# A change to a kernel

A Trainium2 kernel in raw Bass. Each change is traced through the code before it is run; then its result is given, and at the end why.

## The inputs

From the reference program:

~~~python
kernel_name = 'mk_audio_tower_d1_tok_aud1d1024_r4_bf751c'
~~~

The reference program's inputs, by name, type and shape:

~~~text
x: float32 [8, 120000]
L0_tok_W: float32 [256, 80]
L0_tok_b: float32 [256]
L0_tok_ln_gamma: float32 [256]
L0_tok_ln_beta: float32 [256]
L0_attn_Wq: float32 [256, 256]
L0_attn_bq: float32 [256]
L0_attn_Wk: float32 [256, 256]
L0_attn_bk: float32 [256]
L0_attn_Wv: float32 [256, 256]
L0_attn_bv: float32 [256]
L0_attn_Wo: float32 [256, 256]
L0_attn_bo: float32 [256]
L0_ffn_clip_x: float32 [1]
L0_ffn_clip_down: float32 [1]
L0_ffn_w_gate: float32 [704, 256]
L0_ffn_w_up: float32 [704, 256]
L0_ffn_w_down: float32 [256, 704]
~~~

## The kernel

This version passes the check below. Parts that the changes do not touch are left out, as marked.

~~~python
from contextlib import ExitStack
import concourse.bass as bass
from concourse import mybir
F32 = mybir.dt.float32
BF16 = mybir.dt.bfloat16
ALU = mybir.AluOpType
ACT = mybir.ActivationFunctionType
AX = mybir.AxisListType
B, RF, D, H, I = 8, 80, 256, 16, 704
L = 120000 // RF
DH = D // H
P = 128
KB = D // P
T = 125
NT = 4
CH = T * NT
NC = L // CH
NG = B * NC
HB = H // KB
DB = DH // KB
BANK = 512
OFFSETS = [0] + [2 ** k for k in range(L.bit_length()) if 2 ** k < L]
NOFF = len(OFFSETS)
REACH = [sum(off < CH * (c + 1) for off in OFFSETS) for c in range(NC)]
BEFORE = [sum(REACH[:c]) for c in range(NC)]
PER_CLIP = sum(REACH)
PAIRS = [-(-n // 2) for n in REACH]
PAIRS_BEFORE = [sum(PAIRS[:c]) for c in range(NC)]
PAIRS_PER_CLIP = sum(PAIRS)
SUMS_BEFORE = [sum(n // 2 for n in REACH[:c]) for c in range(NC)]
SUMS_PER_CLIP = sum(n // 2 for n in REACH)
QBUF = 3
VBUF = 3
PAD = max(off - CH * c for c in range(NC) for off in OFFSETS[:REACH[c]])
KV = PAD + L
IB = -(-I // P)
ROWS = [min(P, I - P * i) for i in range(IB)]
FULL = I // P
SLOTS = 1 + NOFF
GROUPS = -(-SLOTS // 2)
PARTS = 3
HALVES = (slice(0, 4), slice(4, GROUPS))
RESIDENT = 8
SPILLED = NG - RESIDENT
# ... lines 45 to 47 left out
def later(n):
    return not isinstance(n, int) or n > 0
# ... lines 50 to 52 left out
        b, c, par = b - 1, c + NC, 1 - par
    elif c >= NC:
        b, c, par = b + 1, c - NC, 1 - par
    return None if isinstance(b, int) and not 0 <= b < B else (b, c, par)
def audio_tower(nc, x, tok_w, tok_b, ln_g, ln_b, wq, bq, wk, bk, wv, bv, wo, bo,
# ... lines 58 to 62 left out
    with ctx:
        def sb(name, shape, dt=F32, where=ctx):
            return where.enter_context(nc.sbuf_tensor(name, shape, dt))
        def sem(name):
            return ctx.enter_context(nc.semaphore(name))
        ident = sb("ident", [P, P])
        ident16 = sb("ident16", [P, P], BF16)
        ones = sb("ones", [P, P])
        h2_negmean = sb("h2_negmean", [T, NG * NT])
        h2_rstd = sb("h2_rstd", [T, NG * NT])
        h2_absmax = sb("h2_absmax", [T, NG])
        attention_phase(nc, ctx, sb, sem, ident, ident16, ones, h2_negmean, h2_rstd, h2_absmax, h2_dram,
                        x, tok_w, tok_b, ln_g, ln_b, wq, bq, wk, bk, wv, bv, wo, bo)
        ffn_phase(nc, ctx, sb, sem, ident, ident16, ones, h2_negmean, h2_rstd, h2_absmax, h2_dram,
                  hid_dram, tail_dram, clip_x, clip_down, w_gate, w_up, w_down, out)
def attention_phase(nc, ctx, sb_, sem, ident, ident16, ones, h2_negmean, h2_rstd, h2_absmax, h2_dram,
                    x, tok_w, tok_b, ln_g, ln_b, wq, bq, wk, bk, wv, bv, wo, bo):
    mem = ExitStack()
    with mem:
# ... lines 82 to 113 left out
        vT = sb("vT", [P, 2, KB, KV])
# ... lines 115 to 127 left out
        w3T = sb("w3T", [2 * PARTS * H, GROUPS, NT, P], BF16)
        spread_sel = sb("spread_sel", [2 * PARTS * H, 2, KB, P], BF16)
        wv0 = sb("wv0", [P, KB, CH])
        wvp = sb("wvp", [P, VBUF, 2, KB, CH])
        attnT = sb("attnT", [P, KB, CH])
        xh2 = sb("xh2", [T, NT, D])
        pA = mem.enter_context(nc.psum_tensor("pA", [P, 2, BANK], F32))
        pS = mem.enter_context(nc.psum_tensor("pS", [P, 2, BANK], F32))
# ... lines 136 to 141 stand in the diff
        s_made = sem("head_sum_half_made")
        s_wtr = sem("weights_transposed")
        s_wcp = sem("weights_copied")
        s_x = [sem(f"x_loaded_{c}") for c in range(NC)]
        s_xtr = sem("x_transposed")
# ... lines 147 to 158 left out
        s_hbo = sem("h1_with_bo")
# ... lines 160 to 168 left out
        s_sc = sem("scores_copied")
# ... lines 170 to 189 left out
        s_spread = sem("weights_spread")
        s_wv0 = sem("zero_product_ready")
        s_wv = sem("wv_product")
        s_vsumd = sem("wv_pair_added")
        s_acc = sem("wv_added")
        s_accz = sem("zero_product_added")
        s_at = sem("attention_copied")
        s_wo = sem("wo_product")
        s_h2 = sem("h2_ready")
# ... lines 199 to 205 left out
        with nc.Block() as block:
            @block.sync
            def _(sp):
# ... lines 209 to 224 left out
                def store_h2(b, c, par):
                    g = NC * b + c
                    sp.wait_ge(s_h2, g + 1)
# ... lines 228 to 249 left out
            def _(pe):
# ... lines 251 to 253 left out
                for i, n in enumerate("qkvo"):
                    if later(i - 1):
                        pe.wait_ge(s_wcp, i - 1)
                    bank = (pA, pS, pA, pS)[i]
                    for ob in range(KB):
                        for kb in range(KB):
                            mm = nc.tensor.transpose(bank[:, kb, ob * P:(ob + 1) * P],
                                                     raw_w[n][:, ob, kb * P:(kb + 1) * P], ident[:, :])
                    mm.then_inc(s_wtr, 1)
                for ob in range(KB):
                    mm = nc.tensor.transpose(pW[0:RF, 0, ob * P:(ob + 1) * P], raw_tok[:, ob, :], ident[:, :])
                mm.then_inc(s_wtr, 1)
                for o in range(KB):
                    for kb in range(KB):
                        mm = nc.tensor.matmul(pV[:, 0, 2 * o:2 * o + 2], permute[:, kb, o, :], bias_qk[:, :, kb],
                                              start=(kb == 0), stop=(kb == KB - 1))
                mm.then_inc(s_wtr, 1)
                pe.wait_ge(s_wcp, 6)
                def transpose_x(b, c, par):
                    g = NC * b + c
                    pe.wait_ge(s_x[c], 16 * (b + 1))
                    for t in range(NT):
                        mm = nc.tensor.transpose(pA[0:RF, 0, t * T:(t + 1) * T], x_in[:, c, t, :],
                                                 ident[0:T, 0:T])
                    mm.then_inc(s_xtr, 1)
                def tokenize(b, c, par):
                    g = NC * b + c
                    pe.wait_ge(s_xcp, g + 1)
                    for t in range(NT):
                        mm = nc.tensor.matmul(pA[0:T, t // 2, (t % 2) * D:(t % 2 + 1) * D],
                                              xT[0:RF + 1, t * T:(t + 1) * T], tokT[:, :],
                                              start=True, stop=True)
                    mm.then_inc(s_tok, 1)
                def transpose_xn(b, c, par):
                    g = NC * b + c
                    pe.wait_ge(s_xn, g + 1)
                    for kb in range(KB):
                        for t in range(NT):
                            mm = nc.tensor.transpose(pA[:, kb, t * T:(t + 1) * T],
                                                     xn[:, t, kb * P:(kb + 1) * P], ident[0:T, 0:T])
                    mm.then_inc(s_xntr, 1)
                def project(b, c, par, i):
                    g = NC * b + c
                    n, ob = "kvq"[i // KB], i % KB
                    if i == 0:
                        pe.wait_ge(s_xncp, g + 1)
                    if i >= KB:
                        pe.wait_ge(s_kvq, 6 * g + i - KB + 1)
                    for kb in range(KB):
                        mm = nc.tensor.matmul(pA[:, ob, 0:CH], wT[n][:, kb, ob * P:(ob + 1) * P],
                                              xnT[:, kb, :], start=(kb == 0), stop=(kb == KB - 1))
                    mm.then_inc(s_proj, 1)
                def reduce_scores(b, c, par, o):
                    g = NC * b + c
                    if o == 0 and later(g - 1):
                        pe.wait_ge(s_h2, g - 1)
                    pe.wait_ge(s_qsum, PER_CLIP * b + BEFORE[c] + o + 1)
                    row = 32 * (o % 8 // 2)
                    nc.tensor.matmul(pS[row:row + 32, o // 8, 0:CH], head_sum[:, o % 2, :],
                                     qk[:, (BEFORE[c] + o) % QBUF, 0, :], start=(o % 2 == 0),
                                     stop=(o % 2 == 1 or o == REACH[c] - 1),
                                     tile_position=(0, row)).then_inc(s_red, 1)
                def transpose_scores(b, c, par):
                    g = NC * b + c
                    pe.wait_ge(s_sc, 2 * g + 2)
                    coming = chunk(b, c, par, 2)
                    if coming:
                        pe.wait_ge(s_kvq, 6 * (g + 3))
                    else:
                        pe.wait_ge(s_diff, g)
                    rest = 32 * ((REACH[c] - 8 + 1) // 2)
                    for t in range(NT):
                        nc.tensor.transpose(pT[0:T, t, 0:P], sc[:, 0, t * T:(t + 1) * T], ident[:, :])
                        mm = nc.tensor.transpose(pT[0:T, t, P:P + rest], sc[0:rest, 1, t * T:(t + 1) * T],
                                                 ident[0:rest, 0:rest])
                    mm.then_inc(s_str, 1)
                def transpose_weights(b, c, par):
# ... lines 331 to 338 stand in the diff
                            for t in range(NT):
                                mm = nc.tensor.transpose(p3T[k][0:2 * PARTS * H, s - groups.start, t, 0:T],
# ... lines 341 to 388 stand in the diff
                    if chunk(b, c, par, 1):
                        pe.wait_ge(s_sc, 2 * g + 4)
                    for t in range(NT):
                        for kb in range(KB):
                            mm = nc.tensor.matmul(pS[0:T, t // 2, (t % 2) * D:(t % 2 + 1) * D],
                                                  attnT[:, kb, t * T:(t + 1) * T], wT["o"][:, kb, :],
                                                  start=(kb == 0), stop=(kb == KB - 1))
# ... lines 396 to 409 stand in the diff
                        values(*prev, now, coming)
                        output(*prev)
                    else:
                        transpose_scores(*now)
                        pe.wait_ge(s_diff, 1)
                        transpose_x(*coming)
                        tokenize(*coming)
                for c in range(NC):
# ... lines 418 to 420 left out
                    tokenize(0, c, 0)
                    if c < 2:
                        transpose_xn(0, c, 0)
                        for i in range(3 * KB):
                            project(0, c, 0, i)
                for c in range(NC):
                    slot(0, c, 0)
                with pe.Fori(0, (B - 2) // 2) as i:
                    for u in range(2):
                        for c in range(NC):
                            slot(2 * i + (1 + u), c, 1 - u)
                for c in range(NC):
                    slot(B - 1, c, 1)
# ... lines 434 to 439 left out
            def _(act):
                for i, n in enumerate("qkvo"):
                    act.wait_ge(s_wtr, i + 1)
                    for kb in range(KB):
                        dst, src = wT[n][:, kb, :], (pA, pS, pA, pS)[i][:, kb, 0:D]
# ... lines 445 to 447 left out
                        last = nc.scalar.activation(dst, src, ACT.Copy)
                    last.then_inc(s_wcp, 1)
                act.wait_ge(s_wtr, 5)
                act.wait_ge(s_load, 16 * NLOAD)
                nc.scalar.activation(tokT[0:RF, :], pW[0:RF, 0, 0:D], ACT.Copy).then_inc(s_wcp, 1)
                act.wait_ge(s_wtr, 6)
                biases = pV[:, 0, 0:2 * KB].rearrange("p (o n) -> p o n", n=2)
# ... lines 455 to 464 left out
                def tokenize(b, c, par):
                    g = NC * b + c
                    act.wait_ge(s_tok, g + 1)
                    act.wait_ge(s_shift["tok"], g + 1)
                    if later(g):
                        act.wait_ge(s_h1, g)
                    for t in range(NT):
                        last = nc.scalar.activation(y[:, t, :], pA[0:T, t // 2, (t % 2) * D:(t % 2 + 1) * D],
                                                    ACT.Identity, scale=rstd["tok"][:, t:t + 1],
                                                    bias=shift["tok"][:, t:t + 1])
                    last.then_inc(s_y, 1)
# ... lines 476 to 481 left out
                def normalize(b, c, par):
# ... lines 483 to 487 left out
                    for t in range(NT):
                        last = nc.scalar.activation(xn[:, t, :], h[:, par, NT * c + t, :], ACT.Identity,
                                                    scale=rstd["one"][:, t:t + 1], bias=shift["one"][:, t:t + 1])
                    last.then_inc(s_xn, 1)
                def copy_xn(b, c, par):
                    g = NC * b + c
                    act.wait_ge(s_xntr, g + 1)
                    if later(6 * g):
                        act.wait_ge(s_proj, 6 * g)
                    nc.scalar.activation(xnT[:, :, :], pA[:, :, 0:CH], ACT.Copy).then_inc(s_xncp, 1)
                def project(b, c, par):
                    g = NC * b + c
                    at = slice(PAD + CH * c, PAD + CH * (c + 1))
                    if later(PER_CLIP * (b - 1)):
                        act.wait_ge(s_red, PER_CLIP * (b - 1))
                    for ob in range(KB):
# ... lines 504 to 511 stand in the diff
                        act.wait_ge(s_proj, 6 * g + KB + ob + 1)
                        nc.scalar.activation(vT[:, par, ob, at], pA[:, ob, 0:CH], ACT.Identity,
                                             bias=bias_v[:, ob:ob + 1],
                                             accum_out=vpart[:, par, ob, c:c + 1]).then_inc(s_kvq, 1)
                    if later(PER_CLIP * (b - 1) + BEFORE[c] + REACH[c]):
                        act.wait_ge(s_red, PER_CLIP * (b - 1) + BEFORE[c] + REACH[c])
                    for ob in range(KB):
                        act.wait_ge(s_proj, 6 * g + 2 * KB + ob + 1)
                        nc.scalar.activation(qT[:, ob, CH * c:CH * (c + 1)], pA[:, ob, 0:CH], ACT.Identity,
                                             scale=DH ** -0.5, bias=bias_q[:, ob:ob + 1]).then_inc(s_kvq, 1)
                def copy_scores(b, c, par):
# ... lines 523 to 525 left out
                    n = PER_CLIP * b + BEFORE[c]
                    act.wait_ge(s_red, n + 8)
                    nc.scalar.activation(sc[:, 0, :], pS[:, 0, 0:CH], ACT.Copy).then_inc(s_sc, 1)
                    rest = 32 * ((REACH[c] - 8 + 1) // 2)
                    act.wait_ge(s_red, n + REACH[c])
                    nc.scalar.activation(sc[0:rest, 1, :], pS[0:rest, 1, 0:CH], ACT.Copy).then_inc(s_sc, 1)
                def exps(b, c, par):
                    g = NC * b + c
                    n = REACH[c] * H
# ... lines 535 to 542 left out
                def split_weights(b, c, par, k):
                    g = NC * b + c
                    if k == 0 and later(2 * g):
                        act.wait_ge(s_w3T, 2 * g)
                    ready, done = ((s_wn, s_hi), (s_r1, s_mid), (s_r2, s_lo))[k]
                    act.wait_ge(ready, g + 1)
# ... lines 549 to 556 stand in the diff
                                             p3T[k][0:2 * PARTS * H, 0:groups.stop - groups.start, :, 0:T],
# ... lines 558 to 569 stand in the diff
                    g = NC * b + c
                    act.wait_ge(s_acc, 2 * (PAIRS_PER_CLIP * b + PAIRS_BEFORE[c] + PAIRS[c]))
                    if later(g):
                        act.wait_ge(s_wo, g)
                    nc.scalar.activation(attnT[:, :, :], pV[:, :, 0:CH], ACT.Copy).then_inc(s_at, 1)
                def normalize_h2(b, c, par):
                    g = NC * b + c
                    act.wait_ge(s_shift["two"], g + 1)
                    act.wait_ge(s_h2, g + 1)
                    if later(g):
                        act.wait_ge(s_amax, g)
                    for t in range(NT):
                        last = nc.scalar.activation(xh2[:, t, :], h[:, par, NT * c + t, :], ACT.Identity,
                                                    scale=rstd["two"][:, t:t + 1], bias=shift["two"][:, t:t + 1])
# ... lines 584 to 593 stand in the diff
                    copy_scores(*now)
                    if old:
                        normalize_h2(*old)
# ... lines 597 to 607 stand in the diff
                    if coming:
                        normalize(*coming)
                for c in range(NC):
                    copy_x(0, c, 0)
                    tokenize(0, c, 0)
                    gelu(0, c, 0, 0)
                    normalize(0, c, 0)
                    if c < 2:
                        copy_xn(0, c, 0)
                        project(0, c, 0)
                for c in range(NC):
                    slot(0, c, 0, 0)
                with act.Fori(0, (B - 2) // 2) as i:
                    for u in range(2):
                        for c in range(NC):
                            slot(2 * i + (1 + u), c, 1 - u, i + 1)
                for c in range(NC):
                    slot(B - 1, c, 1, B // 2)
# ... lines 626 to 632 left out
            def _(dve):
# ... lines 634 to 637 left out
                nc.vector.memset(vT[:, :, :, 0:PAD], 0.0).then_inc(s_zero, 1)
                dve.wait_ge(s_load, 16 * NLOAD)
                dve.wait_ge(s_zero, 2)
                def moments(n, g, src):
                    for t in range(NT):
                        last = nc.vector.bn_stats(stats[n][:, t, :], src(t))
                    last.then_inc(s_stat[n], 1)
# ... lines 645 to 652 left out
                    nc.vector.tensor_scalar(negmean[n][:, :], pair[n][:, :, 0], -0.5, None, ALU.mult)
                    nc.vector.tensor_scalar(within[n][:, :], pair[n][:, :, 1], 1.0 / D, LN_EPS, ALU.mult, ALU.add)
                    nc.vector.scalar_tensor_tensor(between[n][:, :], apart[n][:, :], 0.25, apart[n][:, :],
                                                   ALU.mult, ALU.mult).then_inc(s_mv[n], 1)
# ... lines 657 to 659 left out
                def tokenize(b, c, par):
                    g = NC * b + c
                    dve.wait_ge(s_tok, g + 1)
                    moments("tok", g, lambda t: pA[0:T, t // 2, (t % 2) * D:(t % 2 + 1) * D])
                def scale_rows(b, c, par):
                    g = NC * b + c
                    def rows(v):
                        return v[:, :].unsqueeze(1).to_broadcast([T, NT, D])
                    dve.wait_ge(s_y, g + 1)
                    nc.vector.tensor_tensor(y[:, :, :], y[:, :, :], rows(gamma), ALU.mult).then_inc(s_yg, 1)
                    dve.wait_ge(s_yg, g + 1)
                    nc.vector.tensor_tensor(y[:, :, :], y[:, :, :], rows(beta), ALU.add).then_inc(s_yb, 1)
# ... lines 672 to 675 left out
                def sum_values(b, par):
                    dve.wait_ge(s_kvq, 6 * NC * (b + 1))
                    if later(2 * NC * (b - 1)):
                        dve.wait_ge(s_wv0, 2 * NC * (b - 1))
                    nc.vector.tensor_reduce(vsum[:, par, :], vpart[:, par, :, :], AX.X, ALU.add).then_inc(s_vsum, 1)
                def product(b, c, par, o):
                    g = NC * b + c
                    n = PER_CLIP * b + BEFORE[c] + o
# ... lines 684 to 686 left out
                        dve.wait_ge(s_red, n + 1 - QBUF)
                    at = PAD + CH * c - OFFSETS[o]
                    nc.vector.tensor_tensor(qk[:, n_buf(c, o), :, :], qT[:, :, CH * c:CH * (c + 1)],
                                            kT[:, par, :, at:at + CH], ALU.mult).then_inc(s_qk, 1)
                def n_buf(c, o):
# ... lines 692 to 698 stand in the diff
                        back = VBUF if k >= VBUF else k + had - (had - 1 - (had - 1 - k) % VBUF)
                        n = PAIRS_PER_CLIP * b + (PAIRS_BEFORE[c] + k + 1 - back)
# ... lines 701 to 710 stand in the diff
                    dve.wait_ge(s_str, g + 1)
                    tile = pT[0:T, :, 0:n * H]
                    if later(g):
                        dve.wait_ge(s_exp0, g)
                    nc.vector.tensor_reduce(top[:, :, :], tile.rearrange("p t (o h) -> p t h o", h=H),
# ... lines 716 to 725 left out
                def softmax_sum(b, c, par):
                    g = NC * b + c
                    n = REACH[c]
# ... lines 729 to 732 left out
                    nc.vector.scalar_tensor_tensor(denom[:, :, :], e0[:, :, :], float(L - n), esum[:, :, :],
                                                   ALU.mult, ALU.add).then_inc(s_den, 1)
# ... lines 735 to 740 left out
                def residual(b, c, par):
# ... lines 742 to 745 left out
                    nc.vector.tensor_tensor(rows, pS[0:T, :, :].rearrange("p a (t d) -> p (a t) d", t=2), rows,
                                            ALU.add).then_inc(s_h2, 1)
                def moments_h2(b, c, par):
                    g = NC * b + c
                    dve.wait_ge(s_h2, g + 1)
# ... lines 751 to 760 left out
                def slot(b, c, par):
                    now, prev, old, coming = (chunk(b, c, par, n) for n in (0, -1, -2, 3))
                    if old:
                        residual(*old)
                    for o in range(REACH[c]):
                        product(*now, o)
                        if old and o == 4:
                            moments_h2(*old)
                    for o in range(REACH[prev[1]] if prev else 0):
# ... lines 770 to 785 stand in the diff
                        normalize(*coming)
                    if c == 0:
                        sum_values(b, par)
                for c in range(NC):
                    tokenize(0, c, 0)
                    scale_rows(0, c, 0)
                    normalize(0, c, 0)
                for c in range(NC):
                    slot(0, c, 0)
                with dve.Fori(0, (B - 2) // 2) as i:
                    for u in range(2):
                        for c in range(NC):
                            slot(2 * i + (1 + u), c, 1 - u)
                for c in range(NC):
                    slot(B - 1, c, 1)
# ... lines 801 to 803 left out
                for o in range(REACH[-1]):
# ... lines 805 to 810 left out
            def _(pool):
                nc.gpsimd.memset(ident[:, :], 0.0).then_inc(s_const, 1)
# ... lines 813 to 815 left out
                nc.gpsimd.affine_select(out=ident[:, :], in_=ident[:, :], compare_op=ALU.not_equal, fill=1.0,
# ... lines 817 to 830 left out
                nc.gpsimd.memset(spread_sel[:, :, :, :], 0.0).then_inc(s_sel, 1)
                for k in range(PARTS):
                    pool.wait_ge(s_sel, k + 1)
                    v = spread_sel[:, :, :, :].rearrange("p a k (h d) -> p a k h d", h=HB)
# ... lines 835 to 837 left out
                nc.gpsimd.tensor_copy(ident16[:, :], ident[:, :]).then_inc(s_sel, 1)
# ... lines 839 to 841 left out
                def rstds(n, g):
# ... lines 843 to 851 left out
                    nc.gpsimd.tensor_tensor(shift[n][:, :], negmean[n][:, :], rstd[n][:, :], ALU.mult
                                            ).then_inc(s_shift[n], 1)
                def add_blocks(b, c, par, o):
                    pool.wait_ge(s_qk, PER_CLIP * b + BEFORE[c] + o + 1)
                    buf = (BEFORE[c] + o) % QBUF
# ... lines 857 to 863 stand in the diff
                    g = NC * b + c
                    pool.wait_ge(s_xn, g + 1)
                    part = h[:, par, NT * c:NT * c + NT, :]
                    nc.gpsimd.tensor_tensor(part, part, bo_row[:, :].unsqueeze(1).to_broadcast([T, NT, D]),
                                            ALU.add).then_inc(s_hbo, 1)
                def offsets(v, n):
                    return v[:, :, :].unsqueeze(2).to_broadcast([T, NT, n, H])
                def less_zero(b, c, par):
                    g = NC * b + c
                    n = REACH[c]
                    pool.wait_ge(s_exp, g + 1)
                    if later(g):
                        pool.wait_ge(s_lo, g)
                    nc.gpsimd.tensor_tensor(w[:, :, 1:1 + n, :], e[:, :, 0:n * H].rearrange("p t (o h) -> p t o h", h=H),
                                            offsets(e0, n), ALU.subtract).then_inc(s_wd, 1)
                def weights(b, c, par):
                    g = NC * b + c
                    n = REACH[c]
                    pool.wait_ge(s_rden, g + 1)
                    nc.gpsimd.tensor_tensor(w[:, :, 0, :], e0[:, :, :], rden[:, :, :], ALU.mult).then_inc(s_w0, 1)
                    pool.wait_ge(s_wd, g + 1)
                    kept = w[:, :, 1:1 + n, :]
                    nc.gpsimd.tensor_tensor(kept, kept, offsets(rden, n), ALU.mult).then_inc(s_wn, 1)
                def remainder(b, c, par, k):
                    g = NC * b + c
                    part, done = ((s_hi, s_r1), (s_mid, s_r2))[k]
                    pool.wait_ge(part, g + 1)
                    pool.wait_ge(s_wn, g + 1)
                    nc.gpsimd.tensor_tensor(w[:, :, :, :], w[:, :, :, :], w3[:, :, 0:SLOTS, k, :], ALU.subtract
                                            ).then_inc(done, 1)
                def slot(b, c, par):
                    now, prev, old, coming = (chunk(b, c, par, n) for n in (0, -1, -2, 3))
                    for o in range(REACH[c]):
                        add_blocks(*now, o)
                        if old and o == 6:
# ... lines 899 to 916 stand in the diff
                for c in range(NC):
                    rstds("tok", c)
                    rstds("one", c)
                    add_bo(0, c, 0)
                for c in range(NC):
                    slot(0, c, 0)
                with pool.Fori(0, (B - 2) // 2) as i:
                    for u in range(2):
                        for c in range(NC):
                            slot(2 * i + (1 + u), c, 1 - u)
                for c in range(NC):
                    slot(B - 1, c, 1)
                end = (B - 1, NC - 1, 1)
                rstds("two", NG - 2)
                for k in range(REACH[-1] // 2):
                    add_values(*end, k)
                rstds("two", NG - 1)
def ffn_phase(nc, ctx, sb_, sem, ident, ident16, ones, h2_negmean, h2_rstd, h2_absmax, h2_dram,
              hid_dram, tail_dram, clip_x, clip_down, w_gate, w_up, w_down, out):
    mem = ExitStack()
    with mem:
# ... lines 938 to 950 left out
        wscale = {n: sb(f"scale_{n}", [P, v.shape[1]]) for n, v in wmax.items()}
        winv = {n: sb(f"inverse_{n}", [P, v.shape[1]]) for n, v in wmax.items()}
# ... lines 953 to 971 left out
        quant = sb("quant", [T, NG * NT])
        hid_max = sb("hid_max", [P, NG])
        h2 = sb("h2", [T, 2, NT, D])
        quant_shift = sb("quant_shift", [T, NG * NT])
# ... lines 976 to 983 left out
        pT = [mem.enter_context(nc.psum_tensor(f"pT{i}", [P, KB, BANK], BF16)) for i in range(2)]
        pG = mem.enter_context(nc.psum_tensor("pG", [P, 3, BANK], F32))
# ... lines 986 to 993 left out
        s_sc = sem("scale_step")
        s_part = sem("partition_max")
        s_all = sem("global_max")
        s_h2 = [sem(f"h2_loaded_{n}") for n in range(2)]
# ... lines 998 to 1028 left out
        def first_pass(eng, body):
            for g in range(2):
                body(g, g, 0, g, NG - 1 - g)
# ... lines 1032 to 1034 left out
            with eng.Fori(SPILLED // 2, NG // 2 - 1) as i:
                for u in range(2):
                    body(2 * i + u, u, i, 2 * i + (u + 2 - SPILLED), 2)
            for g in range(NG - 2, NG):
                body(g, g % 2, g // 2, g + 2 - SPILLED, NG - 1 - g)
        def second_pass(eng, body):
            for n in range(2):
                body(n, n, 0, SPILLED + n, 2 + n, NG - 1 - n)
# ... lines 1043 to 1045 left out
            with eng.Fori(RESIDENT // 2, NG // 2 - 1) as i:
                for u in range(2):
                    body(2 * i + u, u, i, 2 * i + (u - RESIDENT), u, 2)
            for n in range(NG - 2, NG):
                body(n, n % 2, n // 2, n - RESIDENT, n % 2, NG - 1 - n)
        def hid_at(place, rows=P, blocks=slice(0, IB)):
            at = place if isinstance(place, int) else bass.ds(place, 1)
            v = hid[0:rows, at, blocks, :]
            return v if isinstance(place, int) else v.rearrange("p a i n -> p (a i) n")
        with nc.Block() as block:
            @block.sync
            def _(sp):
# ... lines 1058 to 1065 left out
                def load_h2(g, buf):
                    if later(g - 1):
                        sp.wait_ge(s_xs, g - 1)
                    sp.dma_start(h2[:, buf, :, :], rows_of(g)).then_inc(s_h2[buf], 16)
# ... lines 1070 to 1094 left out
                sp.wait_ge(s_xs, NG)
# ... lines 1096 to 1121 left out
                for buf in range(2):
                    sp.wait_ge(s_out[buf], 8 * NG)
            @block.tensor
            def _(pe):
                pe.wait_ge(s_int, 3)
                n = 0
                for name in "gu":
                    for i in range(IB):
                        if later(n - 1):
                            pe.wait_ge(s_cp, n - 1)
                        for kb in range(KB):
                            mm = nc.tensor.transpose(pT[n % 2][:, kb, 0:ROWS[i]],
                                                     ints[name][0:ROWS[i], i, kb * P:(kb + 1) * P],
                                                     ident16[0:ROWS[i], 0:ROWS[i]])
                        mm.then_inc(s_tr, 1)
                        n += 1
                for i in range(IB):
                    if later(n - 1):
                        pe.wait_ge(s_cp, n - 1)
                    for kb in range(KB):
                        mm = nc.tensor.transpose(pT[n % 2][0:ROWS[i], 0, kb * P:(kb + 1) * P],
                                                 ints["d"][:, kb, i * P:i * P + ROWS[i]], ident16[:, :])
                    mm.then_inc(s_tr, 1)
                    n += 1
                pe.wait_ge(s_wm, DIAG)
                for kb in range(KB):
                    mm = nc.tensor.matmul(pG[0:T, 0, kb * P:(kb + 1) * P], ones[:, 0:T], diag[:, kb, :],
                                          start=True, stop=True)
                mm.then_inc(s_tr, 1)
                pe.wait_ge(s_cp, NTR + 1)
                def transpose_x(g, buf):
# ... lines 1153 to 1155 left out
                    for kb in range(KB):
                        for t in range(NT):
                            mm = nc.tensor.transpose(pT[buf][:, kb, t * P:t * P + T],
                                                     xi[:, buf, t, kb * P:(kb + 1) * P], ident16[0:T, 0:T])
                    mm.then_inc(s_xt, 1)
                def gate_up(g, buf, k, place, follow):
                    pe.wait_ge(s_xcp, g + 1)
                    for i in range(IB):
                        m = ROWS[i]
                        for bank, weights, used, done in ((pG, gateT, s_silu, s_g), (pU, upT, s_hid, s_u)):
                            if later(IB * g + i - 2):
                                pe.wait_ge(used, IB * g + i - 2)
                            for kb in range(KB):
                                mm = nc.tensor.matmul(bank[0:m, i % 3, 0:CH], weights[:, kb, i * P:i * P + m],
                                                      xiT[:, buf, kb, :], start=(kb == 0), stop=(kb == KB - 1))
                            mm.then_inc(done, 1)
# ... lines 1172 to 1175 left out
                pe.wait_ge(s_silu, IB * NG)
                pe.wait_ge(s_hid, IB * NG)
                def down(n, buf, k, g, place, follow):
# ... lines 1179 to 1182 left out
                    for t in range(NT):
                        for i in range(IB):
                            m = ROWS[i]
                            mm = nc.tensor.matmul(bank[0:T, t // 2, (t % 2) * D:(t % 2 + 1) * D],
                                                  hi[0:m, buf, i, t * T:(t + 1) * T], downT[0:m, i, :],
                                                  start=(i == 0), stop=(i == IB - 1))
                    mm.then_inc(s_dn, 1)
                second_pass(pe, down)
            @block.scalar
            def _(act):
# ... lines 1193 to 1208 left out
                act.wait_ge(s_sc, SCALES)
                def normalize(g, buf, k):
                    act.wait_ge(s_h2[buf], 16 * (k + 1))
# ... lines 1212 to 1214 left out
                    for t in range(NT):
                        last = nc.scalar.activation(xs[:, buf, t, :], h2[:, buf, t, :], ACT.Identity,
                                                    scale=qs[:, buf, t:t + 1], bias=qb[:, buf, t:t + 1])
                    last.then_inc(s_xs, 1)
# ... lines 1219 to 1241 left out
                act.wait_ge(s_sc, 2 * SCALES)
# ... lines 1243 to 1247 left out
                act.wait_ge(s_hmax, NG)
                second_pass(act, scale)
            @block.vector
            def _(dve):
# ... lines 1252 to 1281 left out
                def scale(part, everywhere, k, s0, s, inv, seen):
                    dve.wait_ge(s_all, k + 1)
                    nc.vector.tensor_scalar(s0[:, :], everywhere[:, :], clip_sig[:, k:k + 1], None, ALU.mult
                                            ).then_inc(s_sc, 1)
                    dve.wait_ge(s_sc, seen + 1)
                    nc.vector.tensor_scalar(s[:, :], s0[:, :], 1.0 / QMAX, None, ALU.mult).then_inc(s_sc, 1)
                    dve.wait_ge(s_sc, seen + 2)
                    nc.vector.reciprocal(inv[:, :], s[:, :]).then_inc(s_sc, 1)
                    dve.wait_ge(s_sc, seen + 3)
                nc.vector.tensor_reduce(xmax_part[0:T, :], h2_absmax[:, :], AX.X, ALU.max).then_inc(s_part, 1)
                scale(xmax_part, xmax, 0, xs0, x_scale, x_inv, 0)
                nc.vector.tensor_scalar(gate_scale[:, :], wscale["g"][:, :], x_scale[:, :], None, ALU.mult
                                        ).then_inc(s_sc, 1)
                nc.vector.tensor_scalar(up_scale[:, :], wscale["u"][:, :], x_scale[:, :], None, ALU.mult
                                        ).then_inc(s_sc, 1)
                nc.vector.tensor_scalar(quant[:, :], h2_rstd[:, :], x_inv[0:T, :], None, ALU.mult).then_inc(s_sc, 1)
                dve.wait_ge(s_sc, SCALES - 1)
                nc.vector.tensor_tensor(quant_shift[:, :], h2_negmean[:, :], quant[:, :], ALU.mult).then_inc(s_sc, 1)
# ... lines 1300 to 1305 left out
                def hidden(g, buf, k, place, follow):
                    if isinstance(place, int) and place < 2 and later(k):
                        dve.wait_ge(s_hst[buf], 32 * k)
                    for i in range(IB):
# ... lines 1310 to 1312 left out
                        nc.vector.scalar_tensor_tensor(hid_at(place, m, slice(i, i + 1))[:, 0, :] if not isinstance(place, int)
                                                       else hid[0:m, place, i, :], pU[0:m, i % 3, 0:CH],
                                                       up_scale[0:m, i:i + 1], silu[0:m, i % 2, :],
                                                       ALU.mult, ALU.mult).then_inc(s_hid, 1)
# ... lines 1317 to 1324 left out
                dve.wait_ge(s_hmax, NG)
                nc.vector.tensor_reduce(hmax_part[:, :], hid_max[:, :], AX.X, ALU.max).then_inc(s_part, 1)
                scale(hmax_part, hmax, 1, hs0, h_scale, h_inv, SCALES)
                nc.vector.tensor_scalar(out_scale[:, :], down_scale[:, :], h_scale[0:T, :], None, ALU.mult
                                        ).then_inc(s_sc, SCALES - 3)
                dve.wait_ge(s_sc, 2 * SCALES)
# ... lines 1331 to 1339 left out
                def finish(n, buf, k):
# ... lines 1341 to 1344 left out
                    for a in range(2):
                        last = nc.vector.tensor_tensor(res[:, buf, 2 * a:2 * a + 2, :],
                                                       bank[0:T, a, :].rearrange("p (t d) -> p t d", t=2),
                                                       out_scale[:, :].unsqueeze(1).to_broadcast([T, 2, D]), ALU.mult)
                    last.then_inc(s_os, 1)
# ... lines 1350 to 1359 left out
            def _(pool):
# ... lines 1361 to 1363 left out
                pool.wait_ge(s_sc, SCALES)
# ... lines 1365 to 1404 left out
~~~

## The check

Each version is built for the chip and then run in the instruction-level simulator with its race detector on. The run must end, and the outputs must be finite and agree with the reference within bounds. A version can fail by a data race, a semaphore race, a deadlock, NaN or inf, wrong values, a read of memory that it has not written, or a refusal by the build. The simulator fills memory that was never written with NaN and refuses most reads of bytes that still belong to an earlier tile.

## Change 1, to the kernel above

~~~diff
--- before.py
+++ after.py
@@ -136,6 +136,7 @@
         pW = mem.enter_context(nc.psum_tensor("pW", [P, 2, BANK], F32))
         pV = mem.enter_context(nc.psum_tensor("pV", [P, 2, BANK], F32))
         p3T = [bank[:, :, :].bitcast(BF16).rearrange("p a (s t n) -> p (a s) t n", s=2, t=NT) for bank in (pW, pV)]
+        banks = (pW, pS)
         pT = pA[:, :, :].rearrange("p a (t c) -> p (a t) c", t=2)
         s_load = sem("weights_loaded")
         s_const = sem("constants_made")
@@ -331,8 +332,8 @@
                     g = NC * b + c
                     pe.wait_ge(s_lo, g + 1)
                     for k, groups in enumerate(HALVES):
-                        if k == 0 and later(2 * (PER_CLIP * b + BEFORE[c])):
-                            pe.wait_ge(s_wv, 2 * (PER_CLIP * b + BEFORE[c]))
+                        if k == 0 and later(PER_CLIP * b + BEFORE[c]):
+                            pe.wait_ge(s_wv, PER_CLIP * b + BEFORE[c])
                         if k == 1 and later(g):
                             pe.wait_ge(s_at, g)
                         for s in range(groups.start, groups.stop):
@@ -341,48 +342,50 @@
                                                          w3[:, t, 2 * s:2 * s + 2, :, :].rearrange("p s k h -> p (s k h)"),
                                                          ident16[0:T, 0:T])
                         mm.then_inc(s_w3T, 1)
-                def spread(slot, kb):
-                    nc.tensor.matmul(pW[:, kb, 0:CH], spread_sel[:, slot % 2, kb, :],
-                                     w3T[:, slot // 2, :, 0:T], start=True, stop=True).then_inc(s_spread, 1)
+                def spread(slot):
+                    for kb in range(KB):
+                        mm = nc.tensor.matmul(banks[slot % 2][:, kb, 0:CH], spread_sel[:, slot % 2, kb, :],
+                                              w3T[:, slot // 2, :, 0:T], start=True, stop=True)
+                    mm.then_inc(s_spread, 1)
                 def spread_zero(b, c, par):
                     g = NC * b + c
                     pe.wait_ge(s_w3c, 2 * g + 2)
+                    spread(0)
+                def add_zero(b, c, par):
+                    g = NC * b + c
+                    pe.wait_ge(s_wv0, 2 * g + 2)
+                    spread(2)
                     for kb in range(KB):
-                        spread(0, kb)
-                def add_zero(b, c, par):
-                    g = NC * b + c
-                    for kb in range(KB):
-                        pe.wait_ge(s_wv0, 2 * g + kb + 1)
-                        spread(1, kb)
-                    for kb in range(KB):
-                        nc.tensor.matmul(pV[:, kb, 0:CH], ident[:, :], wv0[:, kb, :], start=True,
-                                         stop=False).then_inc(s_accz, 1)
-                def add_pair(b, c, par, k):
-                    last = k == PAIRS[c] - 1
-                    if 2 * k + 1 < REACH[c]:
+                        mm = nc.tensor.matmul(pV[:, kb, 0:CH], ident[:, :], wv0[:, kb, :], start=True, stop=False)
+                    mm.then_inc(s_accz, 1)
+                def add_product(b, c, par, i):
+                    k, kb = i // KB, i % KB
+                    if kb == 0 and 2 * k + 1 < REACH[c]:
                         pe.wait_ge(s_vsumd, SUMS_PER_CLIP * b + SUMS_BEFORE[c] + k + 1)
-                    for kb in range(KB):
-                        nc.tensor.matmul(pV[:, kb, 0:CH], ident[:, :], wvp[:, k % VBUF, 0, kb, :],
-                                         start=False, stop=last).then_inc(s_acc, 1)
+                    nc.tensor.matmul(pV[:, kb, 0:CH], ident[:, :], wvp[:, k % VBUF, 0, kb, :], start=False,
+                                     stop=(k == PAIRS[c] - 1)).then_inc(s_acc, 1)
                 def values(b, c, par, now=None, coming=None):
-                    n0 = 2 * (PER_CLIP * b + BEFORE[c])
+                    n0 = PER_CLIP * b + BEFORE[c]
+                    if now:
+                        pe.wait_ge(s_sc, 2 * (NC * now[0] + now[1]) + 2)
+                    spread(1)
+                    if now:
+                        transpose_scores(*now)
                     add_zero(b, c, par)
+                    items = 0
                     for o in range(REACH[c]):
-                        for kb in range(KB):
-                            pe.wait_ge(s_wv, n0 + 2 * o + kb + 1)
-                            if o + 1 < REACH[c]:
-                                spread(2 + o, kb)
-                        if o % 2 and o >= 3:
-                            add_pair(b, c, par, o // 2 - 1)
-                        if now and o == 1:
-                            transpose_scores(*now)
-                        if coming and o == 5:
+                        pe.wait_ge(s_wv, n0 + o + 1)
+                        if o + 3 <= REACH[c]:
+                            spread(o + 3)
+                        if o >= 3:
+                            add_product(b, c, par, o - 3)
+                        if coming and o == 4:
                             pe.wait_ge(s_diff, NC * now[0] + now[1] + 1)
                             transpose_x(*coming)
-                        if coming and o == 7:
+                        if coming and o == 6:
                             tokenize(*coming)
-                    for k in range(REACH[c] // 2 - 1, PAIRS[c]):
-                        add_pair(b, c, par, k)
+                    for i in range(REACH[c] - 3, KB * PAIRS[c]):
+                        add_product(b, c, par, i)
                 def output(b, c, par):
                     g = NC * b + c
                     pe.wait_ge(s_at, g + 1)
@@ -396,14 +399,14 @@
                     mm.then_inc(s_wo, 1)
                 def slot(b, c, par):
                     now, prev, soon, coming = (chunk(b, c, par, n) for n in (0, -1, 2, 3))
+                    if soon:
+                        transpose_xn(*soon)
                     if prev:
                         transpose_weights(*prev)
-                    if soon:
-                        transpose_xn(*soon)
                     for o in range(REACH[c]):
                         reduce_scores(b, c, par, o)
-                        if soon and 2 <= o < 8:
-                            project(*soon, o - 2)
+                        if soon and 1 <= o < 7:
+                            project(*soon, o - 1)
                         if prev and o == 8:
                             spread_zero(*prev)
                     if prev:
@@ -504,8 +507,8 @@
                         act.wait_ge(s_proj, 6 * g + ob + 1)
                         nc.scalar.activation(kT[:, par, ob, at], pA[:, ob, 0:CH], ACT.Identity,
                                              bias=bias_k[:, ob:ob + 1]).then_inc(s_kvq, 1)
-                    if later(2 * PER_CLIP * (b - 1)):
-                        act.wait_ge(s_wv, 2 * PER_CLIP * (b - 1))
+                    if later(PER_CLIP * (b - 1)):
+                        act.wait_ge(s_wv, PER_CLIP * (b - 1))
                     if later(b - 1):
                         act.wait_ge(s_vsum, b - 1)
                     for ob in range(KB):
@@ -549,8 +552,8 @@
                     nc.scalar.activation(w3[:, :, 0:SLOTS, k, :], w[:, :, :, :], ACT.Copy).then_inc(done, 1)
                 def copy_weights(b, c, par):
                     g = NC * b + c
-                    if later(2 * (PER_CLIP * b + BEFORE[c]) + 2 * g):
-                        act.wait_ge(s_spread, 2 * (PER_CLIP * b + BEFORE[c]) + 2 * g)
+                    if later(PER_CLIP * b + BEFORE[c] + g):
+                        act.wait_ge(s_spread, PER_CLIP * b + BEFORE[c] + g)
                     for k, groups in enumerate(HALVES):
                         act.wait_ge(s_w3T, 2 * g + k + 1)
                         nc.scalar.activation(w3T[:, groups, :, 0:T],
@@ -558,12 +561,11 @@
                                              ACT.Copy).then_inc(s_w3c, 1)
                 def zero_products(b, c, par):
                     g = NC * b + c
-                    n = 2 * (PER_CLIP * b + BEFORE[c]) + 2 * g
                     act.wait_ge(s_vsum, b + 1)
+                    act.wait_ge(s_spread, PER_CLIP * b + BEFORE[c] + g + 1)
+                    if later(g):
+                        act.wait_ge(s_accz, g)
                     for kb in range(KB):
-                        act.wait_ge(s_spread, n + kb + 1)
-                        if later(2 * (g - 1) + kb + 1):
-                            act.wait_ge(s_accz, 2 * (g - 1) + kb + 1)
                         nc.scalar.activation(wv0[:, kb, :], pW[:, kb, 0:CH], ACT.Copy,
                                              scale=vsum[:, par, kb:kb + 1]).then_inc(s_wv0, 1)
                 def copy_attention(b, c, par):
@@ -584,10 +586,11 @@
                     last.then_inc(s_xh2, 1)
                 def slot(b, c, par, turn):
                     now, prev, old, soon, coming = (chunk(b, c, par, n) for n in (0, -1, -2, 2, 3))
+                    if soon:
+                        copy_xn(*soon)
                     if prev:
                         copy_weights(*prev)
                     if soon:
-                        copy_xn(*soon)
                         project(*soon)
                     if prev:
                         zero_products(*prev)
@@ -597,11 +600,12 @@
                     exps(*now)
                     if coming:
                         copy_x(*coming)
-                        tokenize(*coming)
                     split_weights(*now, 0)
                     if coming:
+                        tokenize(*coming)
+                    split_weights(*now, 1)
+                    if coming:
                         gelu(*coming, turn)
-                    split_weights(*now, 1)
                     split_weights(*now, 2)
                     if prev:
                         copy_attention(*prev)
@@ -692,7 +696,6 @@
                     return (BEFORE[c] + o) % QBUF
                 def value(b, c, par, o):
                     g = NC * b + c
-                    n0 = 2 * (PER_CLIP * b + BEFORE[c])
                     k = o // 2
                     if o % 2 == 0:
                         had = PAIRS[c - 1]
@@ -701,10 +704,9 @@
                         if later(n):
                             dve.wait_ge(s_acc, 2 * n)
                     at = PAD + CH * c - OFFSETS[o]
-                    for kb in range(KB):
-                        dve.wait_ge(s_spread, n0 + 2 * (g + 1) + 2 * o + kb + 1)
-                        nc.vector.tensor_tensor(wvp[:, k % VBUF, o % 2, kb, :], pW[:, kb, 0:CH],
-                                                vT[:, par, kb, at:at + CH], ALU.mult).then_inc(s_wv, 1)
+                    dve.wait_ge(s_spread, PER_CLIP * b + BEFORE[c] + g + o + 2)
+                    nc.vector.tensor_tensor(wvp[:, k % VBUF, o % 2, :, :], banks[(o + 1) % 2][:, :, 0:CH],
+                                            vT[:, par, :, at:at + CH], ALU.mult).then_inc(s_wv, 1)
                 def softmax_top(b, c, par):
                     g = NC * b + c
                     n = REACH[c]
@@ -770,16 +772,18 @@
                         value(*prev, o)
                         if o == 1:
                             softmax_top(*now)
-                        if o == 4:
+                        if o == 3:
                             softmax_sum(*now)
                         if coming and o == 7:
                             tokenize(*coming)
+                        if coming and o == 9:
+                            scale_rows(*coming)
                     if coming:
                         if not prev:
                             softmax_top(*now)
                             softmax_sum(*now)
                             tokenize(*coming)
-                        scale_rows(*coming)
+                            scale_rows(*coming)
                     if old:
                         absmax(*old)
                     if coming:
@@ -857,7 +861,7 @@
                     nc.gpsimd.tensor_tensor(qk[:, buf, 0, :], qk[:, buf, 0, :], qk[:, buf, 1, :], ALU.add
                                             ).then_inc(s_qsum, 1)
                 def add_values(b, c, par, k):
-                    pool.wait_ge(s_wv, 2 * (PER_CLIP * b + BEFORE[c]) + 4 * k + 4)
+                    pool.wait_ge(s_wv, PER_CLIP * b + BEFORE[c] + 2 * k + 2)
                     nc.gpsimd.tensor_tensor(wvp[:, k % VBUF, 0, :, :], wvp[:, k % VBUF, 0, :, :],
                                             wvp[:, k % VBUF, 1, :, :], ALU.add).then_inc(s_vsumd, 1)
                 def add_bo(b, c, par):
@@ -899,18 +903,20 @@
                             rstds("two", NC * old[0] + old[1])
                     for k in range(REACH[prev[1]] // 2 if prev else 0):
                         add_values(*prev, k)
+                        if k == 0:
+                            less_zero(*now)
                         if k == 1:
-                            less_zero(*now)
+                            weights(*now)
                         if k == 2:
-                            weights(*now)
+                            remainder(*now, 0)
                         if coming and k == 3:
                             rstds("tok", NC * coming[0] + coming[1])
                     if not prev:
                         less_zero(*now)
                         weights(*now)
+                        remainder(*now, 0)
                         rstds("tok", NC * coming[0] + coming[1])
-                    for k in range(2):
-                        remainder(*now, k)
+                    remainder(*now, 1)
                     if coming:
                         rstds("one", NC * coming[0] + coming[1])
                         add_bo(*coming)
~~~

### Trace

**Step 1. The hunks in order.**
- `banks = (pW, pS)` is new; spreads now alternate between pW and pS.
- `transpose_weights`: the s_wv threshold is halved.
- `spread`, `spread_zero`, `add_zero`, `add_product`, `values`: one s_spread per slot, one s_accz per chunk, single products on s_acc, and `spread(1)` into pS before `transpose_scores`.
- PE slot: `transpose_xn` precedes `transpose_weights`; projections run at o = 1..6.
- ACT: s_wv, s_spread and s_accz thresholds; `copy_xn` moves earlier; `tokenize` and `gelu` interleave differently with the splits.
- DVE `value`: one op over both blocks; `softmax_sum` at o == 3, `scale_rows` at o == 9.
- Pool: `add_values` threshold; `less_zero`, `weights` and `remainder` one pair earlier.

**Step 2. Constants.** L = 1500, NC = 3, NG = 24. REACH = 10, 11, 12; BEFORE = 0, 10, 21; PER_CLIP = 33. PAIRS = 5, 6, 6.

**Step 3. Do the spread counts agree?** A chunk emits slots 0, 1, 2, then `spread(o + 3)` while o + 3 <= REACH, so slots 0..REACH, or REACH + 1 increments. The total before a chunk is PER_CLIP*b + BEFORE[c] + g, which is the `copy_weights` wait. `zero_products` waits for one more (slot 0). `value` o waits for o + 2 more, that is slot o + 1, and reads `banks[(o + 1) % 2]`, where `spread` put it. For chunk 1: prior total 11, zero waits 12, value 0 waits 13. These agree.

**Step 4. Is a bank rewritten before its reader is done?** Slot 2 goes to pW after `pe.wait_ge(s_wv0, 2 * g + 2)`, both zero reads. Slot o + 3 has the parity of slot o + 1, and `pe.wait_ge(s_wv, n0 + o + 1)` says value o has read it. `transpose_weights` into pW waits for all earlier s_wv, and PE has already passed the s_wv0 wait. pV waits on s_at. No overlap inside a chunk.

**Step 5. wv0 and the accumulation.** s_accz rises once per chunk; ACT waits for g. The last of two matmuls carries it, and the Trainium skill (tensor engine page) says matmuls complete in program order. The start=True matmuls open banks 0 and 1 of pV separately. Products i = 0..REACH-4 run in the loop and REACH-3..2*PAIRS-1 after it; for REACH 11 that is 0..7, then 8..11. Pair k = i//2 needs value 2k + 1 <= i + 1, below o = i + 3, and s_vsumd orders the sum. The unpaired k = 5 runs after s_wv 11. s_acc stays two per pair.

**Step 6. Can the wvp ring of three lock?** Value 6 needs pair 0, products 0 and 1 at o = 3, 4. Value 8 needs pair 1, issued at o = 5, 6; value 10 needs pair 2, at o = 7, 8. Each precedes PE's wait for that value.

**Step 7. Do the moved softmax and token steps form a cycle?** Pool k=0 needs s_exp, fed by `softmax_top` at DVE o=1 and `transpose_scores` before the value loop. Pool k=1 needs s_rden from DVE o=3. Pool k=2 needs s_hi; ACT first does `copy_x`, needing PE's `transpose_x` at o=4, which needs only vsumd of pair 0 and value 4 (slot 5, sent at o=2). Pool k=3 needs DVE `tokenize` at o=7, fed by PE `tokenize` at o=6, whose product 3 needs pair 1, already added. ACT `tokenize` then has shift; split 1 has s_r1; DVE `scale_rows` at o=9 waits s_y, available. `gelu` follows, then pool `remainder(*now, 1)` and split 2. No cycle. Every prev has REACH >= 10, so o == 9 occurs.

**Step 8. pA with the reordered `transpose_xn`.** It waits `s_xn` for soon, the previous slot's coming. That value comes after ACT and DVE read pA for tokenization. `project` at o=1 waits s_xncp. `transpose_scores` waits s_kvq 6(g+3), and all six projections are issued by o=6. Fine.

**Step 9. Who last used pS before `spread(1)`?** In a slot with now, `pe.wait_ge(s_sc, 2 * (NC * now[0] + now[1]) + 2)` covers ACT's copy of now's scores, and `reduce_scores` at o=0 waited s_h2 for the older residual. Later, `output` writes pS after s_wv of every value. So slots 1..23 are ordered.

**Step 10. The tail, where now is None.** Slot 23 ends with `output` of g = 22 into pS, s_wo = 23. DVE's `residual` of 22 reads `pS[0:T, :, :]` after that; it cannot run in slot 23, whose old is 21. The remaining `values` call for g = 23 has no now, so the new s_sc wait is skipped and `spread(1)` writes both pS banks. PE's visible waits in between are s_lo 24, s_wv 33*7 + 21 = 252, s_at 23 and s_w3c 48. s_lo 24 comes from ACT's slot 23; s_wv 252 and s_at 23 concern values of 22, before output 22. None follows residual 22.

**Step 11. Did the earlier code need a wait there?** No. It touched pS next in `output` of 23, after s_at 24, which needs values of 23, which DVE issues after its residual of 22 if the tail follows the slot's order. The move of slot 1 into pS takes away that indirect cover. Could s_w3c 48 restore it? Only if ACT's tail runs `normalize_h2` of 22 (which waits s_h2) before `copy_weights` of 23. The slot's order is the opposite: `copy_weights`, `zero_products`, then `normalize_h2`. The tail lines of PE, ACT and DVE are left out, so neither this nor an explicit wait can be checked.

**Step 12. Legality of the wider op.** `value` has one PSUM input, one SBUF input and an SBUF output of shape [128, 2, 500], which the PSUM page allows. Each matmul is 500 columns in one bank. No new space is taken.

**Step 13. vT reuse.** Clip b writes after s_wv 33(b-1), the end of clip b-2, same parity. It agrees; `add_values` waits 2k + 2, also right.

**Step 14. Weighing.** Counts, rings and the steady state hold. The one open place is the final chunk: PE writes pS for slot 1 while DVE may be reading the output product of chunk 22, with no printed wait between them. The race detector would report that as unordered access, ahead of any wrong value. What could save it is an unseen tail wait or tail order. The forecast is a data race on pS in the tail, with considerable doubt.

Verdict before the run: it fails with a data race (chance of passing: 40 in 100).

### Result

The version failed with a data race.

~~~text
PsumBankConflict: PSUM bank conflict (core 0): PE WRITE(pS) and the earlier DVE READ(pS) both use PSUM bank 2, partitions 0-31, and nothing orders them: the earlier instruction is DVE instruction #1510 and engine PE is only synchronized with DVE instructions through #1507.
Prior Instruction I-5825 : DVE TensorTensor wait:S[h1_with_bo]>=23 out=[dt.float32@h_set+4096:[[6144, 125], [1, 1024]]] in=[dt.float32@pS_set:[[1024, 125], [1, 1024]], dt.float32@h_set+4096:[[6144, 125], [1, 1024]]] op=AluOpType.add  update:S[h2_ready]++1
Current Instruction I-2604 :  PE Matmult out=[dt.float32@pS_set:[[1024, 128], [1, 500]]] in=[dt.bfloat16@w3T_set:[[3584, 96], [128, 4], [1, 125]], dt.bfloat16@spread_sel_set+256:[[512, 96], [1, 128]]] start_tensor_calc=True stop_tensor_calc=True tile_size=(128, 128) tile_position=(0, 0) 
~~~

## Trying a fix

Step 10 found it: I-5825 (DVE #1510, `h1_with_bo` >= 23) is `residual` of chunk 22 reading `pS`; I-2604 is the tail's `spread(1)`, ordered only through #1507. PE needs `s_h2` >= 23, which is `NC * b + c`, before that spread when `now` is absent.

~~~diff
--- before.py
+++ after.py
@@ -369,4 +369,6 @@
                     if now:
                         pe.wait_ge(s_sc, 2 * (NC * now[0] + now[1]) + 2)
+                    else:
+                        pe.wait_ge(s_h2, NC * b + c)
                     spread(1)
                     if now:
~~~

The 23rd increment of `s_h2` comes from the residual of chunk 22, so the wait orders its read before the spread. The 24th needs the last `output`, which follows the wait. A deadlock would need DVE's unseen tail to put that residual after its first value; Pool's `rstds("two", NG - 2)` before the tail's sums makes that unlikely. Another fault hidden later in the tail remains possible, but the counts there agree. Chance of passing: 90 in 100.

The patched version passed the check.

The pass confirms the wait for `s_h2` 23, and that the left-out DVE tail runs chunk 22's residual before value 0 of chunk 23; the other order would deadlock. The forecast guessed at that order and called it unlikely to fail, rightly. The patch cures the fault; it only holds the last `values` call of PE until that residual is done. The patched version was not run on a chip. The only printed `spread(1)` call now has a wait in both branches.

## Why change 1 failed

The deciding rule is that two engines on one PSUM bank and quadrant need an order between them, whichever bytes they touch; it is on the Trainium skill's PSUM page.

Before the change all spreads went to pW. pS was next written by `output` of 23 behind s_at 24, hence behind the residual by way of chunk 23's values.

A chip could return wrong values: if the two accesses met in time, the PSUM page gives `PSUM_COLLISION` with wrong reads, and an early write would also destroy the product (not run).

The trace in hindsight. Step 10 decided it: it named `spread(1)` of chunk 23 against the residual of 22. Step 7 says that `transpose_x` at o=4 "needs only" pair 0's sum and value 4, and that leaves out the `pe.wait_ge(s_diff, ...)` printed directly before it. Step 1 says that `remainder` moves one pair earlier; the diff moves only `remainder(*now, 0)`, from after the pair loop to k == 2, and leaves `remainder(*now, 1)` after the loop. Steps 10 and 11 rested on left-out tail lines, and step 11 said so. The failing run settles both doubts: no unseen wait covers the pair, and s_w3c 48 does not bring PE past the residual. The patched version passes with the counts, rings and reordered softmax steps of steps 3 to 8 unchanged, so these hold under the check.

To carry over. When a change moves a write to another PSUM bank and guards it with a wait under a condition such as `if now:`, trace the call where the condition is false and look for a wait, direct or through other engines, that covers the last read or write of that bank and quadrant by another engine.
